# A change to a kernel

A Trainium2 kernel in raw Bass for eight cores. Each change is traced through the code before it is run; then its result is given, and at the end why.

## The inputs

From the reference program:

~~~python
kernel_name = 'mk_conv_seq_d2_conv_nchw512_594d44'
~~~

The reference program's inputs, by name, type and shape, before any split over the cores:

~~~text
x: float32 [8, 512, 32, 32]
L0_conv_w_qkv: float32 [1536, 512]
L0_conv_w_proj: float32 [512, 512]
L0_conv_gamma: float32 [512]
L0_conv_beta: float32 [512]
L1_conv_norm_w: float32 [512]
L1_conv_norm_b: float32 [512]
L1_conv_qkv_w: float32 [1536, 512]
L1_conv_qkv_b: float32 [1536]
L1_conv_proj_w: float32 [512, 512]
L1_conv_proj_b: float32 [512]
~~~

## The kernel

This version passes the check below. Parts that the changes do not touch are left out, as marked.

~~~python
import math
from contextlib import ExitStack
import concourse.bass as bass
import concourse.mybir as mybir
import numpy as np
F32 = mybir.dt.float32
F16 = mybir.dt.float16
ALU = mybir.AluOpType
ACT = mybir.ActivationFunctionType
AX = mybir.AxisListType
CORES = 8
LAYERS = 2
P = 128
HALF = 64
COLS = 512
GROUP = 64
EPS = 1e-5
WEIGHT_SCALE = 16.0
SHIFT_UNIT = 1024.0
# ... lines 20 to 26 stand in the diff
A_SLOTS = ((15, 28), (13, 27), (13, 27))
SHIFT_A = (28, 28, 27)
TURN_SLOTS = (None, (14, 16), (13, 15), (10, 11))
V_SLOTS = ((16, 25), (16, 30), (18, 30))
LAST_V_SLOTS = (0, 5)
# ... lines 32 to 39 stand in the diff
QKV, PROJ = "qkv", "proj"
WEIGHT_SETS = (((0, 0), (QKV, 0, 2), (18, 20, 22, 24)), ((0, 1), (QKV, 0, 3), (3, 5, 7, 9)),
               ((0, 1), (QKV, 1, 0), (20, 22, 24, 26)), ((0, 2), (PROJ, 0), (4, 6, 22, 24)),
               ((0, 2), (QKV, 1, 1), (8, 10, 18, 20)), ((0, 3), (QKV, 1, 2), (7, 9, 11, 13)),
               ((1, 0), (QKV, 1, 3), (18, 20, 22, 24)), ((1, 2), (PROJ, 1), (4, 6, 22, 24)))
def spread(pieces, first, last):
    slots = last + 1 - first
    return {first + n: (-(-pieces * n // slots), -(-pieces * (n + 1) // slots)) for n in range(slots)}
def build_program():
    C, N = 512, 1024
    CT = C // P
    PAIRS = CT
    MT = N // P
    NH = N // COLS
    QT = COLS // P
    PW = 3 * P
    ATT = PAIRS * SLOTS
    UNITS = ATT // MT
# ... lines 58 to 62 left out
    assert (MT, NH, 2 * NH * MT) == (8, 2, SLOTS)
# ... lines 64 to 70 left out
    for L in range(LAYERS):
        items += [("v", L, 0, 1)]
        for p in range(PAIRS):
            if p < PAIRS - 1:
# ... lines 75 to 77 left out
            if p:
                items += [("turn", L, p - 1, half) for half in range(NH)]
            if p < PAIRS - 1:
                items += [("v", L, p + 1, half) for half in range(2 if p < PAIRS - 2 else 1)]
            if p == PAIRS - 1:
                items += [("part", L, ot, nh) for ot in range(CT) for nh in range(NH)]
        items += [("turn", L, PAIRS - 1, half) for half in range(NH)]
        items += [("final", L, ot, nh) for ot in range(CT) for nh in range(NH)]
    INDEX = {item: n for n, item in enumerate(items)}
# ... lines 87 to 96 stand in the diff
                if q < PAIRS:
                    maxima += [("max", L, q, h, nt, mh) for mh in range(2) for nt in range(MT)] + [("shift", L, q, h, 0)]
    MAX_INDEX = {m: n for n, m in enumerate(maxima)}
    SHIFTS = {m: n for n, m in enumerate(m for m in maxima if m[0] == "shift")}
    def side_slots(p):
        looks = p < PAIRS - 1
        maxes = {t: [] for t in range(SLOTS)}
        first, to = B_SLOTS[p]
# ... lines 105 to 109 left out
        if p == 0:
            first, to = OPEN_MAX_SLOTS
            for n, t in enumerate(range(first, to)):
                maxes[t].append(("max", 0, 0, MT - QT // 2 + n // 2, n % 2))
# ... lines 114 to 123 left out
        if p:
            for half, t in enumerate(TURN_SLOTS[p]):
                evict[t + 1].append(("turn", p - 1, half))
        def deal(its, size, first, last):
            pieces = [(it, k) for it in its for k in range(size)]
            for t, (k0, k1) in spread(len(pieces), first, last).items():
# ... lines 130 to 136 left out
        if p < PAIRS - 1:
            deal([("v", p + 1, half) for half in range(2 if p < PAIRS - 2 else 1)], 4 * 3 * CT, *V_SLOTS[p])
        if p == PAIRS - 1:
            deal([("v", p, 1)], 4 * 3 * CT, *LAST_V_SLOTS)
            deal([("part", ot, nh) for ot in range(CT) for nh in range(NH)], 3 * (CT - 1), *PART_SLOTS)
        return maxes, products, evict
    SIDE = [side_slots(p) for p in range(PAIRS)]
# ... lines 144 to 156 stand in the diff
    in_time = [((QKV, 0, p), k) for p in range(2) for k in range(CT)] + [WEIGHTS[at] for at in sorted(WEIGHTS)]
    W_DONE = {it: n + 1 for n, it in enumerate(in_time)}
    with ExitStack() as ctx:
        def sb(name, shape, dt):
            return ctx.enter_context(nc.sbuf_tensor(name, shape, dt))
        def bank(name):
            return ctx.enter_context(nc.psum_tensor(name, [P, COLS], F32))
        def sem(name):
            return ctx.enter_context(nc.semaphore(name))
# ... lines 166 to 169 left out
        x_f32 = sb("x_f32", [P, CT, N], F32)
        x_hi = sb("x_hi", [P, CT, N], F16)
        x_lo = sb("x_lo", [P, CT, N], F16)
# ... lines 173 to 186 left out
        open_whole = {it: o_hi_f32[:, n * COLS:(n + 1) * COLS] for n, it in enumerate((Q0, Q1, K0, K1))}
# ... lines 188 to 200 left out
        recip = sb("recip", [P, 2, QT], F32)
# ... lines 202 to 212 left out
        tmp = [sb(f"tmp{n}", [P, CT], F32) for n in range(2)]
        delta = sb("delta", [P, CT], F32)
        res_bias = sb("res_bias", [P, CT], F32)
        minus_half = sb("minus_half", [P, CT], F32)
        s_bank = [bank("s_bank0"), bank("s_bank1")]
        m_bank = [bank("m_bank0"), bank("m_bank1")]
        o_bank = [bank("o_bank0"), bank("o_bank1")]
        g_bank = [bank("g_bank0"), bank("g_bank1")]
        open_bank = {Q0: o_bank[0], Q1: o_bank[1], K0: g_bank[0], K1: g_bank[1], "v": s_bank[1]}
        x_loaded = [sem(f"x_loaded{k}") for k in range(CT)]
        w_loaded = [sem(f"w_loaded{k}") for k in range(CT)]
        pair_loaded = [sem(f"pair_loaded{p}") for p in range(1, PAIRS)]
        next_loaded = [sem(f"next_loaded{n}") for n in range(2)]
        proj_loaded, params_loaded = sem("proj_loaded"), sem("params_loaded")
        const_step, const_ready, params_ready = sem("const_step"), sem("const_ready"), sem("params_ready")
        w_high, w_low, x_high, x_low = sem("w_high"), sem("w_low"), sem("x_high"), sem("x_low")
        x_low_pool = sem("x_low_pool")
        open_made, open_act, open_low, open_rest = sem("open_made"), sem("open_act"), sem("open_low"), sem("open_rest")
        g_made, g_high, g_free, g_free_act = sem("g_made"), sem("g_high"), sem("g_free"), sem("g_free_act")
        q_copied = [sem(f"q_copied{h}") for h in range(2)]
        k_copied = [sem(f"k_copied{h}") for h in range(2)]
        max_made, max_read = sem("max_made"), sem("max_read")
        rows_joined = sem("rows_joined")
        shift_placed = [sem("shift_placed0"), sem("shift_placed1")]
        late_shift_placed = sem("late_shift_placed")
        s_made, p_made, p_rest, p_rest_last = sem("s_made"), sem("p_made"), sem("p_rest"), sem("p_rest_last")
        o_made, o_recip, o_read = sem("o_made"), sem("o_recip"), sem("o_read")
        links = sem("links")
        y_made, x1_made, h_made = sem("y_made"), sem("x1_made"), sem("h_made")
        squared, x_squared, x_summed = sem("squared"), sem("x_squared"), sem("x_summed")
        xy_made, xy_summed, xy_own = sem("xy_made"), sem("xy_summed"), sem("xy_own")
        sums_ready = sem("sums_ready")
        mean_made = [sem(f"mean_made{n}") for n in range(2)]
        var_ready = [sem(f"var_ready{n}") for n in range(2)]
        rstd_ready = [sem(f"rstd_ready{n}") for n in range(2)]
        norm_ready = sem("norm_ready")
        out_ready, stored = sem("out_ready"), sem("stored")
        block = ctx.enter_context(nc.Block())
        def own(h):
            return slice(h * HALF, (h + 1) * HALF)
        def shift_row(h):
            return HALF if h == 0 else 0
        def half_cols(nh):
            return slice(nh * COLS, (nh + 1) * COLS)
        def bank_of(item):
            return g_bank[INDEX[item] % 2]
        def free(item):
            return (g_free_act, ACT_FREES[item] + 1) if item[0] == "part" else (g_free, DVE_FREES[item] + 1)
# ... lines 261 to 265 left out
        def pair_cols(p):
            return slice(p * PW, (p + 1) * PW)
        def proj_cols(ot):
            return slice(3 * C + ot * P, 3 * C + (ot + 1) * P)
        def qkv_cols(p, which):
            return slice(p * PW + which * P, p * PW + (which + 1) * P)
# ... lines 272 to 279 stand in the diff
            return w[:, k, pair_cols(name[2])], stage(*name[1:])[:, k, :]
        def open_part(it):
            return "qk".index(it[0]), it[1]
        @block.sync
        def _(sp):
            def copy_q(L, p, h):
                sp.dma_start(q_a[own(1 - h), p % 2, h, :], q_a[own(h), p % 2, h, :]).then_inc(q_copied[h], 16)
            def copy_k(L, p, h):
                sp.dma_start(k_b[own(h), p % 2, h, :], k_a[own(h), p % 2, h, :]).then_inc(k_copied[h], 16)
            def place_shift(L, p, h, part=None):
                n = MAX_INDEX[("shift", L, p, h, part or 0)]
                sp.wait_ge(max_read, n + 1)
                r, (t0, t1), slot = shift_row(h), (0, MT), h
                if part is not None:
                    t0, t1, slot = part * QT, (part + 1) * QT, 2 * part
                row = q_b[r:r + 1, p % 2, h, t0 * P:t1 * P].rearrange("o (a n) -> o a n", a=t1 - t0)
                done = late_shift_placed if part == 1 else shift_placed[h]
                sp.dma_start(row, shift_rows[0:t1 - t0, slot, :]).then_inc(done, 16)
            def open_layer(L):
                for what, h in ((K1, 0), (K1, 1), (Q1, 0), (Q1, 1)):
                    sp.wait_ge(open_act, L * ACTS + OPEN_ACT[("high", what, h)] + 1)
# ... lines 301 to 306 stand in the diff
                k = 2 * part
                sp.dma_start(proj_in[:, :, :], w_proj[L][k * P:(k + 2) * P, :].rearrange("(k p) n -> p k n", p=P))\
                    .then_inc(proj_loaded, 16)
            def load_next(p, before):
                sp.wait_ge(w_low, W_DONE[before, CT - 1])
                sp.dma_start(stage(1, p), w_qkv[1][:, pair_cols(p)].rearrange("(k p) n -> p k n", p=P))\
                    .then_inc(next_loaded[p % 2], 16)
            def attend(L):
                for p in range(PAIRS):
                    if p < PAIRS - 1:
                        sp.wait_ge(g_high, HIGHS[("qk", L, p + 1, 1)] + 1)
# ... lines 318 to 320 left out
                    if p < PAIRS - 1:
                        sp.wait_ge(g_high, HIGHS[("qk", L, p + 1, 3)] + 1)
                        for h in range(2):
                            copy_k(L, p + 1, h)
                    if L == 0 and p == 0:
                        load_next(0, (QKV, 0, 0))
                        load_next(1, (QKV, 0, 1))
                    if L == 0 and p > 1:
                        load_next(p, (QKV, 1, p - 2))
                    if L == 1 and p == 0:
                        load_proj(1, 0)
                    if p == 2:
                        load_proj(L, 1)
                    if p < PAIRS - 1:
# ... lines 335 to 341 stand in the diff
                    .then_inc(pair_loaded[p - 1], 16)
            load_proj(0, 0)
            open_layer(0)
            attend(0)
            open_layer(1)
            attend(1)
            for n in range(CT * NH):
                ot, nh = n // NH, n % NH
                sp.wait_ge(out_ready, n + 1)
                sp.dma_start(out[ot * P:(ot + 1) * P, half_cols(nh)], y[:, ot, half_cols(nh)]).then_inc(stored, 16)
            sp.wait_ge(stored, 16 * CT * NH)
        @block.gpsimd
        def _(pool):
# ... lines 355 to 365 left out
            for g in range(P // GROUP):
                area = slice(g * GROUP, (g + 1) * GROUP)
                step(pool.memset(group_mean[area, area], 1.0 / (GROUP * N)))
            step(pool.memset(minus_half[:, :], -0.5))
            for st in range(2):
                for h in range(2):
                    r = shift_row(h)
                    step(pool.memset(k_b[own(1 - h), st, h, :], 0.0))
                    step(pool.memset(k_b[r:r + 1, st, h, :], SHIFT_UNIT))
                    step(pool.memset(q_b[own(1 - h), st, h, :], 0.0))
                step(pool.memset(v[:, st, :, :, HALF:HALF + 1], 1.0))
                pool.engine_nop().then_inc(const_ready, 1)
            def low_parts(L):
                for j in range(POOL_RESTS):
                    u, mt = (2 * j) // MT, (2 * j) % MT
                    pool.wait_ge(p_made, L * ATT + 2 * j + 2)
                    pool.tensor_tensor(p_lo[:, u % 2, mt:mt + 2, :],
                                       p_f32[:, j % RING, :].rearrange("p (t n) -> p t n", t=2),
                                       p_hi[:, u % 2, mt:mt + 2, :], ALU.subtract).then_inc(p_rest, 1)
            def open_layer(L):
                for n, it in enumerate(open_rests):
                    what = it if it == "v" else it[0]
                    if n:
                        pool.wait_ge(open_rest, L * RESTS + n)
                    pool.wait_ge(open_act, L * ACTS + max(OPEN_ACT[("whole", what)],
                                                          OPEN_ACT[("high", "v") if it == "v" else ("high", *it)]) + 1)
                    if it == "v":
                        ins = pool.tensor_tensor(v[:, 0, 0:QT, :, VL:VL + HALF],
                                                 open_whole["v"].rearrange("p (m h d) -> p m h d", m=QT, h=2),
                                                 v[:, 0, 0:QT, :, 0:HALF], ALU.subtract)
                    else:
                        (which, nh), h = open_part(what), it[1]
                        upper, lower, rows = ((q_a, q_b, own(h)), (k_a, k_a, own(1 - h)))[which]
                        ins = pool.tensor_tensor(lower[rows, 0, h, half_cols(nh)], open_whole[what][own(h), :],
                                                 upper[own(h), 0, h, half_cols(nh)], ALU.subtract)
                    ins.then_inc(open_rest, 1)
                pool.wait_ge(open_rest, (L + 1) * RESTS)
            def root(n):
                pool.wait_ge(var_ready[n], 1)
                pool.tensor_tensor(rstd[n][:, :], var[n][:, :], minus_half[:, :], ALU.pow).then_inc(rstd_ready[n], 1)
            def x_times_y(ot):
                pool.wait_ge(y_made, NH * (ot + 1))
# ... lines 408 to 414 stand in the diff
            pool.wait_ge(p_rest, POOL_RESTS)
            for ot in range(CT - 1):
                x_times_y(ot)
            for n in range(2):
                root(n)
# ... lines 420 to 424 left out
        def _(pe):
            def qkv_terms(p, which, k, cols):
                wh, wl = w_hi[:, k, qkv_cols(p, which)], w_lo[:, k, qkv_cols(p, which)]
                return [(wh, x_hi[:, k, cols]), (wh, x_lo[:, k, cols]), (wl, x_hi[:, k, cols])]
            def v_terms(p, mt):
                rows, terms = slice(mt * P, (mt + 1) * P), []
                for k in range(CT):
                    wh, wl = w_hi[:, k, qkv_cols(p, 2)], w_lo[:, k, qkv_cols(p, 2)]
                    terms += [(x_hi[:, k, rows], wh), (x_hi[:, k, rows], wl), (x_lo[:, k, rows], wh)]
                return terms
            def proj_terms(ot, nh, c0, c1):
                cols, terms = half_cols(nh), []
                for c in range(c0, c1):
                    wh, wl = w_hi[:, c, proj_cols(ot)], w_lo[:, c, proj_cols(ot)]
                    terms += [(wh, o_hi[:, c, cols]), (wh, o_lo[:, c, cols]), (wl, o_hi[:, c, cols])]
                return terms
# ... lines 441 to 444 left out
            def products(item, k0=0, k1=None):
# ... lines 446 to 448 left out
                if what == "qk":
                    terms = [t for k in range(CT) for t in qkv_terms(a, b // 2, k, half_cols(b % 2))]
                elif what == "v":
                    terms = [t for j in range(4) for t in v_terms(a, 4 * b + j)]
                    areas = [g[:, j * P:(j + 1) * P] for j in range(4)]
                else:
                    terms = proj_terms(a, b, *((0, CT - 1) if what == "part" else (CT - 1, CT)))
                run = len(terms) // len(areas)
                k1 = len(terms) if k1 is None else k1
                if k0 == 0:
                    claim(item)
                for k in range(k0, k1):
                    last = pe.matmul(areas[k // run], *terms[k], start=(k % run == 0), stop=(k % run == run - 1))
                if k1 == len(terms):
                    last.then_inc(g_made, 1)
            def maximum(item):
                what, L, p, h, *rest = item
                n = MAX_INDEX[item]
                if n >= 2:
                    pe.wait_ge(max_read, n - 1)
                m = m_bank[n % 2]
                if what == "shift":
                    pe.wait_ge(rows_joined, SHIFTS[item] + 1)
# ... lines 472 to 478 stand in the diff
                item = ("turn", L, p, half)
                claim(item)
                pe.wait_ge(o_read, L * UNITS + 4 * p + 3 + half)
                g = bank_of(item)
                for j in range(QT):
                    last = pe.transpose(g[:, j * P:(j + 1) * P], o_pair[:, half * QT + j, :], ident[:, :])
                last.then_inc(g_made, 1)
            def scores(L, T):
                p, h, nh, mt = T // SLOTS, (T % SLOTS) // (NH * MT), (T // MT) % NH, T % MT
                st, s, G = p % 2, s_bank[T % 2], L * ATT + T
                if T == 0:
                    pe.wait_ge(open_low, (L + 1) * LOWS)
                if T == 1:
                    pe.wait_ge(open_act, (L + 1) * ACTS)
                if G >= 2:
                    pe.wait_ge(p_made, G - 1)
                if T % (NH * MT) == 0:
                    pe.wait_ge(shift_placed[h], 16 * (L * PAIRS + p + 1))
                for g, t in ((0, 0), (1, 0 if p else QK_FIRST[0] - 1)):
                    if T % SLOTS == t:
                        pe.wait_ge(q_copied[g], 16 * (L * PAIRS + p + 1))
                        pe.wait_ge(k_copied[g], 16 * (L * PAIRS + p + 1))
                if T == MT:
                    pe.wait_ge(late_shift_placed, 16 * (L + 1))
                    pe.wait_ge(open_rest, L * RESTS + OPEN_REST[(Q1, 0)] + 1)
                if T == NH * MT:
                    pe.wait_ge(open_rest, (L + 1) * RESTS)
                keys = slice(mt * P, (mt + 1) * P)
                pe.matmul(s[:, :], k_a[:, st, h, keys], q_a[:, st, h, half_cols(nh)], start=True, stop=False)
                pe.matmul(s[:, :], k_b[:, st, h, keys], q_b[:, st, h, half_cols(nh)], start=False, stop=True)\
                    .then_inc(s_made, 1)
            def weighted_sum(L, u, q):
                p, h, buf = u // 4, (u // 2) % 2, u % 2
                st, o, U = p % 2, o_bank[buf], L * UNITS + u
                if q == 0:
# ... lines 514 to 516 left out
                    if u == 0:
                        pe.wait_ge(open_rest, L * RESTS + OPEN_REST["v"] + 1)
# ... lines 519 to 521 left out
                for mt in range(MT):
# ... lines 523 to 525 left out
                    last = pe.matmul(o[:, c:c + HALF + 1], lo, v[:, st, mt, h, 0:HALF + 1], start=False,
                                     stop=(mt == MT - 1))
                if q == QT - 1:
                    last.then_inc(o_made, 1)
            def last_sum(L, mt):
                p, u = PAIRS - 1, UNITS - 1
# ... lines 532 to 538 left out
                for q in range(QT):
                    c, first, last = q * (HALF + 1), mt == 0 and q == 0, mt == MT - 1 and q == QT - 1
# ... lines 541 to 545 left out
                    ins = pe.matmul(o[:, c:c + HALF + 1], lo, v[:, st, mt, h, 0:HALF + 1], start=False, stop=last,
# ... lines 547 to 549 left out
            def open_products(L, it, k):
                which, nh = open_part(it)
                terms = qkv_terms(0, which, k, half_cols(nh))
                for n, term in enumerate(terms):
                    last = pe.matmul(open_bank[it][:, :], *term, start=(k == 0 and n == 0),
                                     stop=(k == CT - 1 and n == len(terms) - 1))
                if k == CT - 1:
                    last.then_inc(open_made, 1)
# ... lines 558 to 585 stand in the diff
                products(("v", L, 0, 1), 0, size // 2)
                pe.wait_ge(const_ready, 1)
                maximum(("shift", L, 0, 0, 0))
# ... lines 589 to 595 stand in the diff
                for p in range(PAIRS):
                    maxes, side, _ = SIDE[p]
                    for t in range(SLOTS):
                        T = p * SLOTS + t
                        scores(L, T)
                        for m in maxes[t]:
# ... lines 602 to 607 stand in the diff
                        if p and t in TURN_SLOTS[p]:
                            turn(L, p - 1, TURN_SLOTS[p].index(t))
                        for it, k0, k1 in side[t]:
                            if it == ("qk", 1, 0) and k0 == 0 and L == 0:
                                pe.wait_ge(const_ready, 2)
                            if it[0] == "qk" and it[2] == 0 and k0 == 0:
                                pe.wait_ge(w_low, W_DONE[(QKV, L, it[1]), CT - 1])
                            if it == ("part", 0, 0) and k0 == 0:
                                pe.wait_ge(w_low, W_DONE[(PROJ, L), CT - 1])
                                pe.wait_ge(*free(("turn", L, PAIRS - 2, 1)))
# ... lines 618 to 620 left out
                        if p == PAIRS - 1:
                            for mt in LAST_SUM_SLOTS.get(t, ()):
                                last_sum(L, mt)
            def close(L):
                turn(L, PAIRS - 1, 0)
                for mt in range(1 + max(LAST_SUM_SLOTS[SLOTS - 1]), MT):
                    last_sum(L, mt)
                turn(L, PAIRS - 1, 1)
            def final(L, ot):
                for nh in range(NH):
                    if ot == 0:
                        pe.wait_ge(*free(("turn", L, PAIRS - 1, nh)))
                    products(("final", L, ot, nh))
# ... lines 634 to 657 left out
        def _(act):
            def weights_high(name, k):
                target, source = weight_parts(name, k, w_hi)
                act.activation(target, source, ACT.Copy, scale=WEIGHT_SCALE).then_inc(w_high, 1)
# ... lines 662 to 670 left out
            def open_layer(L):
                for n, (what, it, *h) in enumerate(open_acts):
                    if L == 0 and n in OPEN_WEIGHT_ACTS:
                        later_weights((QKV, 0, 1), OPEN_WEIGHT_ACTS[n])
                    act.wait_ge(open_made, L * len(OPEN_MADE) + OPEN_MADE[it] + 1)
                    source = open_bank[it]
                    if it == "v":
                        target = open_whole["v"] if what == "whole" else v[:, 0, 0:QT, :, 0:HALF]
                        if what == "high":
                            source = source[:, :].rearrange("p (m h d) -> p m h d", m=QT, h=2)
                        else:
                            source = source[:, :]
                        ins = act.activation(target, source, ACT.Copy)
                    else:
                        which, nh = open_part(it)
                        rows = own(h[0]) if h else slice(0, P) if it == Q1 else own(1)
                        target = (q_a, k_a)[which][rows, 0, h[0], half_cols(nh)] if h else open_whole[it][rows, :]
                        ins = act.activation(target, source[rows, :], ACT.Identity, bias=bias(L, which * CT, rows))
                    ins.then_inc(open_act, 1)
                evict(("v", L, 0, 1))
            def evict(item):
                what, L, a, b = item
                act.wait_ge(g_made, INDEX[item] + 1)
                g, cols = bank_of(item), half_cols(b % 2)
                if what == "qk":
                    which, st = b // 2, a % 2
                    for h in range(2):
                        last = act.activation((q_a, k_a)[which][own(h), st, h, cols], g[own(h), :], ACT.Identity,
                                              bias=bias(L, which * CT + a, own(h)))
                    last.then_inc(g_high, 1)
                elif what == "v":
                    act.activation(v[:, a % 2, 4 * b:4 * b + 4, :, 0:HALF],
                                   g[:, :].rearrange("p (m h d) -> p m h d", m=4, h=2), ACT.Copy).then_inc(g_high, 1)
                elif what == "turn":
                    act.activation(o_hi[:, a, cols], g[:, :], ACT.Identity, bias=bias(L, 2 * CT + a)).then_inc(g_high, 1)
                else:
                    if L == 0:
                        act.wait_ge(x_squared, a + 1)
                    act.activation(y[:, a, cols], g[:, :], ACT.Identity, scale=UNSCALE,
                                   bias=res_bias[:, a:a + 1] if L else no_bias[:, :]).then_inc(g_free_act, 1)
            def exps(L, T):
# ... lines 712 to 718 left out
                act.activation(p_f32[:, j % RING, half_cols(T % 2)], s[:, :], ACT.Exp, scale=EXP_SCALE)
                act.activation(p_hi[:, u % 2, T % MT, :], s[:, :], ACT.Exp, scale=EXP_SCALE).then_inc(p_made, 1)
            def squares_of_x(k):
                act.activation(y[:, k, :], x_f32[:, k, :], ACT.Square, accum_out=x_sums[:, 1, k:k + 1])\
                    .then_inc(x_squared, 1)
            def attend(L):
                for p in range(PAIRS):
# ... lines 726 to 734 left out
            def close(L):
                evict(("turn", L, PAIRS - 1, 0))
                evict(("turn", L, PAIRS - 1, 1))
            def squares_of_y(ot):
                act.wait_ge(y_made, NH * (ot + 1))
                act.activation(squares[:, ot, :], y[:, ot, :], ACT.Square, accum_out=sums0[:, 1, ot:ot + 1])\
                    .then_inc(squared, 1)
            def sum_of_xy(ot):
                act.wait_ge(xy_made, ot + 1)
                act.activation(squares[:, CT + ot, :], xy[:, ot, :], ACT.Copy, accum_out=xy_sum[:, ot:ot + 1])\
                    .then_inc(xy_summed, 1)
            def x_round(k):
                act.wait_ge(norm_ready, 1)
# ... lines 748 to 758 stand in the diff
            close(0)
            squares_of_y(0)
            squares_of_y(1)
            sum_of_xy(0)
            squares_of_y(2)
            squares_of_y(3)
# ... lines 765 to 773 left out
        def _(dve):
            def weights_low(name, k):
                high, source = weight_parts(name, k, w_hi)
                target, _ = weight_parts(name, k, w_lo)
                dve.wait_ge(w_high, W_DONE[name, k])
                dve.scalar_tensor_tensor(out=target, in0=source, scalar=WEIGHT_SCALE, in1=high, op0=ALU.mult,
                                         op1=ALU.subtract).then_inc(w_low, 1)
            def qk_low(L, p, which, nh, h, source):
                upper, lower, rows = ((q_a, q_b, own(h)), (k_a, k_a, own(1 - h)))[which]
                c, cols = which * CT + p, half_cols(nh)
                return dve.scalar_tensor_tensor(out=lower[rows, p % 2, h, cols], in0=source[own(h), :],
                                                scalar=bias(L, c, own(h)), in1=upper[own(h), p % 2, h, cols],
                                                op0=ALU.add, op1=ALU.subtract)
            def v_low(p, half, source):
                return dve.tensor_tensor(v[:, p % 2, 4 * half:4 * half + 4, :, VL:VL + HALF],
                                         source[:, :].rearrange("p (m h d) -> p m h d", m=4, h=2),
                                         v[:, p % 2, 4 * half:4 * half + 4, :, 0:HALF], ALU.subtract)
            def evict(item):
                what, L, a, b = item
                g, cols = bank_of(item), half_cols(b % 2)
                if what == "part":
                    if L:
                        dve.wait_ge(g_free_act, ACT_FREES[item] + 1)
                        dve.tensor_tensor(y[:, a, cols], y[:, a, cols], x_f32[:, a, cols], ALU.add).then_inc(y_made, 1)
                    return
                dve.wait_ge(g_high, HIGHS[item] + 1)
                if what == "qk":
                    for h in range(2):
                        last = qk_low(L, a, b // 2, b % 2, h, g)
                elif what == "v":
                    last = v_low(a, b, g)
                else:
                    last = dve.scalar_tensor_tensor(out=o_lo[:, a, cols], in0=g[:, :], scalar=bias(L, 2 * CT + a),
                                                    in1=o_hi[:, a, cols], op0=ALU.add, op1=ALU.subtract)
                last.then_inc(g_free, 1)
            def read_maximum(item):
                what, L, p, h, *rest = item
                n = MAX_INDEX[item]
                dve.wait_ge(max_made, n + 1)
                m = m_bank[n % 2]
                if what == "shift":
                    tiles, slot = (MT, h) if p or h else (QT, 2 * rest[0])
                    dve.tensor_scalar(shift_rows[0:tiles, slot, :], m[0:tiles, 0:P], -1.0 / SHIFT_UNIT, SHIFT_BONUS,
                                      ALU.mult, ALU.add).then_inc(max_read, 1)
                else:
                    nt, mh = rest
                    dve.tensor_reduce(maxes[:, h, mh, nt:nt + 1], m[:, :], AX.X, ALU.max).then_inc(max_read, 1)
            def join_rows(item):
                _, L, p, h, part = item
                t = slice(0, MT) if p or h else slice(part * QT, (part + 1) * QT)
                target = row_max if p or h else row_max[:, 0:QT]
# ... lines 825 to 827 left out
            def divide(L, u):
                h, nh, U, p = (u // 2) % 2, u % 2, L * UNITS + u, u // 4
                dve.wait_ge(o_made, U + 1)
                if u % 4 == 0 and U:
                    dve.wait_ge(g_made, INDEX[("turn", L, p - 1, 1) if p else ("turn", L - 1, PAIRS - 1, 1)] + 1)
                o = o_bank[u % 2][:, 0:QT * (HALF + 1)].rearrange("p (q d) -> p q d", d=HALF + 1)
                dve.reciprocal(recip[:, u % 2, :], o[:, :, HALF]).then_inc(o_recip, 1)
                dve.wait_ge(o_recip, U + 1)
# ... lines 836 to 853 stand in the diff
                    maxes_at, _, evictions = SIDE[p]
                    for t in range(SLOTS):
                        T = p * SLOTS + t
                        if T == OPEN_MAX_SLOTS[1]:
                            join_rows(("shift", L, 0, 0, 1))
                        if t == SHIFT_B[p]:
                            join_rows(("shift", L, p, 1, 0))
                        if p < PAIRS - 1 and t == SHIFT_A[p]:
                            join_rows(("shift", L, p + 1, 0, 0))
                        for m in maxes_at[t]:
                            read_maximum(of_layer(L, m))
# ... lines 865 to 868 left out
                        if L == 0 and p == X_SUM_PAIR and t in X_SUM_SLOTS:
                            k = X_SUM_SLOTS[t]
                            dve.tensor_reduce(x_sums[:, 0, k:k + 1], x_f32[:, k, :], AX.X, ALU.add).then_inc(x_summed, 1)
                        if (L, p, t - 1) in WEIGHTS:
                            weights_low(*WEIGHTS[L, p, t - 1])
            def last_rest(L, T):
                u, j = T // MT, T // 2
                dve.wait_ge(p_made, L * ATT + T + 1)
                dve.tensor_tensor(p_lo[:, u % 2, T % MT, :], p_f32[:, j % RING, half_cols(T % 2)],
                                  p_hi[:, u % 2, T % MT, :], ALU.subtract).then_inc(p_rest_last, 1)
            def close(L):
# ... lines 880 to 883 left out
                evict(("turn", L, PAIRS - 1, 0))
                evict(("turn", L, PAIRS - 1, 1))
# ... lines 886 to 891 left out
            def final(L, ot, nh):
                item, cols = ("final", L, ot, nh), half_cols(nh)
                dve.wait_ge(g_made, INDEX[item] + 1)
                if nh == 0:
                    dve.wait_ge(g_free_act, ACT_FREES[("part", L, ot, 1)] + 1)
                    if L:
                        dve.wait_ge(y_made, CT * NH + NH * (ot + 1))
                if L == 0:
                    ins = dve.scalar_tensor_tensor(out=y[:, ot, cols], in0=bank_of(item)[:, :], scalar=UNSCALE,
                                                   in1=y[:, ot, cols], op0=ALU.mult, op1=ALU.add,
                                                   accum_out=sums0[:, 2 * nh, ot:ot + 1])
                    ins.then_inc(g_free, 1)
                    dve.engine_nop().then_inc(y_made, 1)
                else:
                    ins = dve.scalar_tensor_tensor(out=y[:, ot, cols], in0=bank_of(item)[:, :], scalar=UNSCALE,
                                                   in1=y[:, ot, cols], op0=ALU.mult, op1=ALU.add)
                    ins.then_inc(out_ready, 1)
                    dve.engine_nop().then_inc(g_free, 1)
            def variance(n):
# ... lines 911 to 914 left out
                dve.scalar_tensor_tensor(out=var[n][:, :], in0=mean[n][:, 1, :], scalar=EPS, in1=square[n][:, :],
                                         op0=ALU.add, op1=ALU.subtract).then_inc(var_ready[n], 1)
            def sum_of_xy(ot):
                dve.wait_ge(y_made, NH * (ot + 1))
                dve.scalar_tensor_tensor(out=squares[:, CT + ot, :], in0=y[:, ot, :], scalar=1.0, in1=x_f32[:, ot, :],
                                         op0=ALU.mult, op1=ALU.mult, accum_out=xy_sum[:, ot:ot + 1])
                dve.engine_nop().then_inc(xy_own, 1)
            def factors0():
# ... lines 923 to 929 left out
                dve.wait_ge(y_made, NH * CT)
# ... lines 931 to 936 left out
                link(dve.tensor_tensor(off, offset[0][:, :], t, ALU.subtract),
# ... lines 938 to 946 left out
            def residual(ot):
                dve.scalar_tensor_tensor(out=x_f32[:, ot, :], in0=y[:, ot, :], scalar=norm_a[0][:, ot:ot + 1],
                                         in1=x_f32[:, ot, :], op0=ALU.mult, op1=ALU.add).then_inc(x1_made, 1)
            def factors1():
                a = norm_a[1][:, :]
                ins = dve.tensor_tensor(delta[:, :], mean[1][:, 0, :], norm_b[0][:, :], ALU.subtract)
# ... lines 953 to 955 left out
                link(dve.tensor_tensor(norm_b[1][:, :], offset[1][:, :], tmp[1][:, :], ALU.subtract))
                dve.engine_nop().then_inc(norm_ready, 1)
            def normalise(ot):
                dve.wait_ge(x1_made, ot + 1)
                dve.tensor_scalar(h_f32[:, ot, :], x_f32[:, ot, :], norm_a[1][:, ot:ot + 1], norm_b[1][:, ot:ot + 1],
# ... lines 961 to 972 stand in the diff
            open_layer(0)
            attend(0)
            close(0)
            for n in range(NH * CT):
                final(0, n // NH, n % NH)
# ... lines 978 to 995 left out
            for ot in range(CT):
                for nh in range(NH):
                    final(1, ot, nh)
# ... lines 999 to 1021 left out
~~~

## The check

Each version is built for the chip and then run in the instruction-level simulator with its race detector on. The run must end, and the outputs must be finite and agree with the reference within bounds. A version can fail by a data race, a semaphore race, a deadlock, NaN or inf, wrong values, a read of memory that it has not written, or a refusal by the build. The simulator fills memory that was never written with NaN and refuses most reads of bytes that still belong to an earlier tile.

## Change 1, to the kernel above

~~~diff
--- before.py
+++ after.py
@@ -20,7 +20,6 @@
 HEADROOM = 256.0
 SLOTS = 32
 QK_FIRST = (3, 1, 1)
-OPEN_V_FROM = 2
 OPEN_MAX_SLOTS = (0, 4)
 B_SLOTS = ((5, 12), (1, 12), (0, 12), (0, 10))
 SHIFT_B = (12, 12, 12, 12)
@@ -32,8 +31,8 @@
 PART_SLOTS = (13, 28)
 SUM_SLOTS = {2: 0, 3: 1, 5: 2, 7: 3}
 LAST_SUM_SLOTS = {29: (0,), 30: (1,), 31: (2, 3)}
-OPEN_WEIGHT_ACTS = {8: 0, 9: 1, 10: 2, 12: 3}
-OPEN_WEIGHT_MAXIMA = {1: 0, 3: 1, 5: 2, 7: 3}
+OPEN_WEIGHT_ACTS = {6: 0, 8: 1, 11: 2, 13: 3}
+OPEN_WEIGHT_MAXIMA = {3: 0, 8: 1, 9: 2, 10: 3}
 X_SUM_PAIR = 3
 X_SUM_SLOTS = {18: 0, 20: 1, 22: 2, 24: 3}
 X_SQUARE_SLOTS = {13: 0, 17: 1, 21: 2, 25: 3}
@@ -87,10 +86,12 @@
     DVE_FREES = {item: n for n, item in enumerate(i for i in items if i[0] != "part")}
     ACT_FREES = {item: n for n, item in enumerate(i for i in items if i[0] == "part")}
     HIGHS = {item: n for n, item in enumerate(i for i in items if i[0] in ("qk", "v", "turn"))}
+    OPEN_MAXIMA = ([(nt, mh) for mh in range(2) for nt in range(QT)],
+                   [(nt, mh) for nt in range(QT, MT) for mh in range(2)])
     maxima = []
     for L in range(LAYERS):
         for part in range(2):
-            maxima += [("max", L, 0, 0, nt, mh) for nt in range(part * QT, (part + 1) * QT) for mh in range(2)]
+            maxima += [("max", L, 0, 0, nt, mh) for nt, mh in OPEN_MAXIMA[part]]
             maxima += [("shift", L, 0, 0, part)]
         for p in range(PAIRS):
             for q, h in ((p, 1), (p + 1, 0)):
@@ -144,13 +145,13 @@
     def of_layer(L, it):
         return (it[0], L, *it[1:])
     Q0, Q1, K0, K1 = ("q", 0), ("q", 1), ("k", 0), ("k", 1)
-    OPEN_MADE = {it: n for n, it in enumerate([Q0, K0, K1, Q1, "v"])}
-    open_acts = [("high", Q0, 0), ("high", K0, 0), ("high", K1, 0), ("high", K0, 1), ("high", K1, 1),
-                 ("whole", K0), ("whole", K1), ("high", Q0, 1), ("whole", Q0), ("high", Q1, 0), ("whole", Q1),
-                 ("high", Q1, 1), ("high", "v"), ("whole", "v")]
+    OPEN_MADE = {it: n for n, it in enumerate([Q0, K0, "v", K1, Q1])}
+    open_acts = [("high", Q0, 0), ("high", K0, 0), ("high", K0, 1), ("high", Q0, 1), ("whole", K0), ("high", "v"),
+                 ("high", K1, 0), ("whole", Q0), ("high", K1, 1), ("whole", K1), ("whole", "v"), ("high", Q1, 0),
+                 ("high", Q1, 1), ("whole", Q1)]
     OPEN_ACT = {it: n for n, it in enumerate(open_acts)}
     open_lows = [(Q0, 0), (K0, 0), (K1, 0)]
-    open_rests = [(K0, 1), (K1, 1), (Q0, 1), (Q1, 0), (Q1, 1), "v"]
+    open_rests = [(K0, 1), (Q0, 1), (K1, 1), "v", (Q1, 0), (Q1, 1)]
     OPEN_REST = {it: n for n, it in enumerate(open_rests)}
     ACTS, LOWS, RESTS = len(open_acts), len(open_lows), len(open_rests)
     WEIGHTS = {(*at, t): (name, k) for at, name, slots in WEIGHT_SETS for k, t in enumerate(slots)}
@@ -272,8 +273,10 @@
         def bias(L, column, rows=slice(0, P)):
             return qkv_bias[rows, column:column + 1] if L else no_bias[rows, :]
         POOL_RESTS = ATT // 2 - 1
-        def x_split(L, k):
-            return {0: (x_low, k + 1), 1: (x_low, CT + 1 + k // 2) if k in (0, CT - 1) else (x_low_pool, k)}[L]
+        def x_split(L, k, nh):
+            if L == 0:
+                return x_low, nh * CT + k + 1
+            return (x_low, NH * CT + 1 + k // 2) if k in (0, CT - 1) else (x_low_pool, k)
         def weight_parts(name, k, w):
             if name[0] == PROJ:
                 return w[:, k, 3 * C:4 * C], proj_in[:, k % 2, :]
@@ -301,6 +304,8 @@
                     (copy_k if what == K1 else copy_q)(L, 0, h)
                 place_shift(L, 0, 0, 0)
                 place_shift(L, 0, 0, 1)
+            def load_x(k, nh):
+                sp.dma_start(x_f32[:, k, half_cols(nh)], x[k * P:(k + 1) * P, half_cols(nh)]).then_inc(x_loaded[k], 16)
             def load_proj(L, part):
                 if part or L:
                     sp.wait_ge(w_low, W_DONE[(PROJ, L if part else L - 1), 1 if part else CT - 1])
@@ -335,7 +340,9 @@
                         place_shift(L, p + 1, 0)
             for k in range(CT):
                 sp.dma_start(stage(0, 0)[:, k, :], w_qkv[0][k * P:(k + 1) * P, pair_cols(0)]).then_inc(w_loaded[k], 16)
-                sp.dma_start(x_f32[:, k, :], x[k * P:(k + 1) * P, :]).then_inc(x_loaded[k], 16)
+                load_x(k, 0)
+            for k in range(CT):
+                load_x(k, 1)
             sp.dma_start(params[:, :], params_dram).then_inc(params_loaded, 16)
             for p in range(1, PAIRS):
                 sp.dma_start(stage(0, p), w_qkv[0][:, pair_cols(p)].rearrange("(k p) n -> p k n", p=P))\
@@ -408,7 +415,7 @@
                 pool.tensor_tensor(xy[:, ot, :], x_f32[:, ot, :], y[:, ot, :], ALU.mult).then_inc(xy_made, 1)
             def x_rest(k):
                 pool.wait_ge(h_made, k + 1)
-                pool.wait_ge(x_high, CT + k + 1)
+                pool.wait_ge(x_high, NH * CT + k + 1)
                 pool.tensor_tensor(x_lo[:, k, :], h_f32[:, k, :], x_hi[:, k, :], ALU.subtract).then_inc(x_low_pool, 1)
             open_layer(0)
             low_parts(0)
@@ -472,7 +479,7 @@
                     pe.transpose(m[:, 0:P], full_rows, ident).then_inc(max_made, 1)
                 else:
                     nt, mh = rest
-                    rows = slice(0, P) if p else own(h)
+                    rows = slice(0, P) if p or h else own(h)
                     pe.matmul(m[:, :], q_a[rows, p % 2, h, nt * P:(nt + 1) * P], k_a[rows, p % 2, h, half_cols(mh)],
                               start=True, stop=True).then_inc(max_made, 1)
             def turn(L, p, half):
@@ -558,28 +565,34 @@
             def open_layer(L):
                 for k in range(CT):
                     pe.wait_ge(w_low, W_DONE[(QKV, L, 0), k])
-                    pe.wait_ge(*x_split(L, k))
+                    pe.wait_ge(*x_split(L, k, 0))
                     if k == 0 and L:
                         pe.wait_ge(o_read, L * UNITS)
                         pe.wait_ge(*free(("final", L - 1, CT - 1, NH - 1)))
-                    for it in (Q0, K0, K1):
+                    for it in (Q0, K0):
                         open_products(L, it, k)
-                pe.wait_ge(open_act, L * ACTS + OPEN_ACT[("high", K1, 0)] + 1)
                 if L:
                     pe.wait_ge(p_made, L * ATT)
                 terms = [t for j in range(QT) for t in v_terms(0, j)]
-                run, done = len(terms) // QT, 0
-                for n in range(2 * QT):
-                    maximum(("max", L, 0, 0, n // 2, n % 2))
-                    if n < CT:
-                        open_products(L, Q1, n)
-                    for k in range(len(terms) * max(0, n + 1 - OPEN_V_FROM) // (2 * QT - OPEN_V_FROM)):
-                        if k < done:
-                            continue
-                        c, done = k // run, k + 1
-                        last = pe.matmul(open_bank["v"][:, c * P:(c + 1) * P], *terms[k], start=(k % run == 0),
-                                         stop=(k % run == run - 1))
+                run = len(terms) // QT
+                for k, term in enumerate(terms):
+                    c = k // run
+                    last = pe.matmul(open_bank["v"][:, c * P:(c + 1) * P], *term, start=(k % run == 0),
+                                     stop=(k % run == run - 1))
                 last.then_inc(open_made, 1)
+                for k in range(CT):
+                    pe.wait_ge(*x_split(L, k, 1))
+                    open_products(L, K1, k)
+                    if k == 0:
+                        pe.wait_ge(open_act, L * ACTS + OPEN_ACT[("high", K0, 0)] + 1)
+                    maximum(("max", L, 0, 0, *OPEN_MAXIMA[0][k]))
+                for k in range(CT):
+                    open_products(L, Q1, k)
+                    if k == 1:
+                        pe.wait_ge(open_act, L * ACTS + OPEN_ACT[("high", K1, 0)] + 1)
+                    if k:
+                        maximum(("max", L, 0, 0, *OPEN_MAXIMA[0][QT + k - 1]))
+                maximum(("max", L, 0, 0, *OPEN_MAXIMA[0][2 * QT - 1]))
                 pe.wait_ge(open_act, L * ACTS + OPEN_ACT[("whole", K1)] + 1)
                 pe.wait_ge(open_low, (L + 1) * LOWS)
                 size = len(terms)
@@ -589,7 +602,7 @@
                 pe.wait_ge(open_act, L * ACTS + OPEN_ACT[("high", Q1, 0)] + 1)
                 rest = range(2 * QT, 2 * MT - OPEN_MAX_SLOTS[1])
                 for n in rest:
-                    maximum(("max", L, 0, 0, n // 2, n % 2))
+                    maximum(("max", L, 0, 0, *OPEN_MAXIMA[1][n - 2 * QT]))
                     a = size // 2 + (n - rest.start) * (size // 2) // len(rest)
                     products(("v", L, 0, 1), a, size // 2 + (n + 1 - rest.start) * (size // 2) // len(rest))
             def attend(L):
@@ -602,6 +615,9 @@
                             if m == ("max", p + 1, 0, 0, 0):
                                 pe.wait_ge(q_copied[0], 16 * (L * PAIRS + p + 2))
                                 pe.wait_ge(*free(("qk", L, p + 1, 2)))
+                            if m == ("max", 0, 1, 0, 0):
+                                pe.wait_ge(open_rest, L * RESTS + OPEN_REST[(K1, 1)] + 1)
+                                pe.wait_ge(q_copied[1], 16 * (L * PAIRS + 1))
                             if m == ("max", p + 1, 0, 0, 1):
                                 pe.wait_ge(*free(("qk", L, p + 1, 3)))
                             maximum(of_layer(L, m))
@@ -748,11 +764,15 @@
                 act.wait_ge(x1_made, k + 1)
                 act.activation(x_hi[:, k, :], x_f32[:, k, :], ACT.Identity, scale=norm_a[1][:, k:k + 1],
                                bias=norm_b[1][:, k:k + 1]).then_inc(x_high, 1)
+            def split_x(k, nh):
+                act.wait_ge(x_loaded[k], 16 * (nh + 1))
+                act.activation(x_hi[:, k, half_cols(nh)], x_f32[:, k, half_cols(nh)], ACT.Copy).then_inc(x_high, 1)
             for k in range(CT):
                 act.wait_ge(w_loaded[k], 16)
                 weights_high((QKV, 0, 0), k)
-                act.wait_ge(x_loaded[k], 16)
-                act.activation(x_hi[:, k, :], x_f32[:, k, :], ACT.Copy).then_inc(x_high, 1)
+                split_x(k, 0)
+            for k in range(CT):
+                split_x(k, 1)
             act.wait_ge(const_ready, 1)
             open_layer(0)
             attend(0)
@@ -836,18 +856,24 @@
                 dve.tensor_tensor(o_pair[:, nh * QT:(nh + 1) * QT, own(h)], o[:, :, 0:HALF],
                                   recip[:, u % 2, :].unsqueeze(2).to_broadcast([P, QT, HALF]), ALU.mult)\
                     .then_inc(o_read, 1)
+            def low(L, it, h):
+                dve.wait_ge(open_act, L * ACTS + OPEN_ACT[("high", it, h)] + 1)
+                qk_low(L, 0, *open_part(it), h, open_bank[it]).then_inc(open_low, 1)
             def open_layer(L):
-                for it, h in open_lows:
-                    dve.wait_ge(open_act, L * ACTS + OPEN_ACT[("high", it, h)] + 1)
-                    qk_low(L, 0, *open_part(it), h, open_bank[it]).then_inc(open_low, 1)
-                for n in range(2 * QT):
-                    read_maximum(("max", L, 0, 0, n // 2, n % 2))
+                for it, h in open_lows[0:2]:
+                    low(L, it, h)
+                for n, (nt, mh) in enumerate(OPEN_MAXIMA[0]):
+                    if n == QT:
+                        low(L, *open_lows[2])
+                    read_maximum(("max", L, 0, 0, nt, mh))
                     if L == 0 and n in OPEN_WEIGHT_MAXIMA:
                         weights_low((QKV, 0, 1), OPEN_WEIGHT_MAXIMA[n])
                 join_rows(("shift", L, 0, 0, 0))
                 read_maximum(("shift", L, 0, 0, 0))
                 for n in range(2 * QT, 2 * MT - OPEN_MAX_SLOTS[1]):
-                    read_maximum(("max", L, 0, 0, n // 2, n % 2))
+                    read_maximum(("max", L, 0, 0, *OPEN_MAXIMA[1][n - 2 * QT]))
+                    if L == 0 and n in OPEN_WEIGHT_MAXIMA:
+                        weights_low((QKV, 0, 1), OPEN_WEIGHT_MAXIMA[n])
                 evict(("v", L, 0, 1))
             def attend(L):
                 for p in range(PAIRS):
@@ -961,12 +987,17 @@
                                   ALU.mult, ALU.add).then_inc(h_made, 1)
             def x_rest(k):
                 dve.wait_ge(h_made, k + 1)
-                dve.wait_ge(x_high, CT + k + 1)
+                dve.wait_ge(x_high, NH * CT + k + 1)
                 dve.tensor_tensor(x_lo[:, k, :], h_f32[:, k, :], x_hi[:, k, :], ALU.subtract).then_inc(x_low, 1)
+            def x_rest_half(k, nh):
+                cols = half_cols(nh)
+                dve.wait_ge(x_high, nh * CT + k + 1)
+                dve.tensor_tensor(x_lo[:, k, cols], x_f32[:, k, cols], x_hi[:, k, cols], ALU.subtract).then_inc(x_low, 1)
             for k in range(CT):
                 weights_low((QKV, 0, 0), k)
-                dve.wait_ge(x_high, k + 1)
-                dve.tensor_tensor(x_lo[:, k, :], x_f32[:, k, :], x_hi[:, k, :], ALU.subtract).then_inc(x_low, 1)
+                x_rest_half(k, 0)
+            for k in range(CT):
+                x_rest_half(k, 1)
             dve.wait_ge(const_ready, 1)
             dve.wait_ge(params_loaded, 16)
             dve.tensor_scalar(qkv_bias, qkv_bias, WEIGHT_SCALE, None, ALU.mult).then_inc(params_ready, 1)
~~~

### Trace

1. The hunks, in order.
 - Constants: `OPEN_V_FROM` goes; `OPEN_WEIGHT_ACTS` and `OPEN_WEIGHT_MAXIMA` change.
 - `OPEN_MAXIMA`: new order of the opening maxima, hence of `MAX_INDEX` and the `m_bank` turns.
 - `OPEN_MADE`, `open_acts`, `open_rests`: reordered; semaphores `open_made`, `open_act`, `open_rest`.
 - `x_split` takes `nh`; counts on `x_low`.
 - SP: `load_x(k, nh)` loads x in two halves; `x_loaded[k]` now gets two increments of 16.
 - Pool `x_rest`: waits `x_high` at `NH * CT + k + 1`.
 - PE `maximum`: h = 1 of pair 0 contracts all 128 partitions of `q_a`, `k_a`.
 - PE `open_layer`: order Q0/K0, v, K1, Q1 with maxima between; banks o, g, s_bank[1], m.
 - PE `attend`: two waits before `("max", 0, 1, 0, 0)`.
 - ACT: `split_x` per half; DVE: `low`, `open_layer`, `x_rest_half`.

2. `x_low` and `x_high` counts. DVE makes `x_low` 1..4 for half 0 and 5..8 for half 1. `x_split(0, 3, 0)` is 4 and `x_split(0, 0, 1)` is 5: right. In layer 1, k=0 waits 9 and k=3 waits 10, from the two DVE `x_rest` calls that the old formula also counted. `x_high` reaches 8 in the opening, so `NH * CT + k + 1` = 9..12 is right.

3. Opening bank order. PE finishes Q0, K0, v, K1, Q1, which is `OPEN_MADE` 0..4. The opening v reads `x_hi[:, k, rows]` for mt 0..3, columns 0..511, so half 0 is enough. K1 waits `x_split(L, k, 1)`, and Q1 follows K1 on the PE. In layer 1, v enters s_bank[1] after `pe.wait_ge(p_made, L * ATT)`; o and g banks are covered by `o_read` and the last `final` wait at k == 0. These close.

4. Opening maxima. `OPEN_MAXIMA[0]` is (0,0),(1,0),(2,0),(3,0),(0,1)...(3,1). The first, after K1 with k=0, needs Q0 and K0 high for h=0: open_act indices 0 and 1; the PE waits for count 2. Number 4 is the first with mh=1, issued at Q1 k=1 after the wait for `("high", K1, 0)`, index 6. The last four of part 1 are (6,0),(6,1),(7,0),(7,1), which match `MT - QT // 2 + n // 2, n % 2` in slots 0..3. PE and DVE agree on the order.

5. Could this cycle? DVE reads maxima 0..3, and at n=3 `weights_low` for k=0 waits for the weight that ACT makes before its act 6. ACT gets there after act 5, `("high", "v")`, which needs open_made 3; the PE made v before any maximum. DVE at n=4 runs `low(K1, 0)`, needing act 6 and hence K1. The PE reaches K1's last product with maxima 0..2 issued; maximum 2 waits `max_read` 1, which DVE gives after the two first lows. No cycle. At n=8 DVE needs weight 1, from before act 8. At n=9 and n=10 it needs weights 2 and 3, before acts 11 and 13; acts 11 and 12 need Q1, complete on the PE before its shift. Each is reached. The body of `later_weights` is left out.

6. Bank reuse before `products(("v", L, 0, 1), ...)`. The PE waits for act 9, `("whole", K1)`, and `open_low` 3. By act 9 the K0 acts 1, 2, 4 and K1 acts 6, 8, 9 are done, and the two DVE lows of K0 and K1 are counted. Either g bank is free. s_bank[1] is protected at T = 1 by the wait for all `ACTS`.

7. Full rows for h=1. `q_a[0:128, 0, 1]` holds q high on own(1) and its DMA copy on own(0); `k_a` holds k high on own(1) and the Pool's rest on own(0). The added wait reaches `OPEN_REST[(K1, 1)] + 1` = 3, and Pool waits between its rests, so (K0,1) is included. The `q_copied[1]` wait is for 16·(4L+1). That copy waits for `("high", Q1, 1)`, act 12, which follows Q0's act 3, so both halves are copied. The new operand bytes are written first and the product is still of q with k. Closes.

8. The rest order. `OPEN_REST["v"]` is 3, `(Q1, 0)` is 4; the waits use the table. Pool waits the maximum of the whole and high acts for each item, so (Q0,1) waits act 7 and v waits act 10. `low_parts` follows `RESTS`. The location of `open_whole["v"]` is in a left-out line, so aliasing with it cannot be judged.

9. The loads. SP issues for k=0..3: `stage` rows, then `load_x(k, 0)`; then `load_x(k, 1)` for k=0..3. Both halves of one k carry `.then_inc(x_loaded[k], 16)`, with no SP wait between them. ACT waits `act.wait_ge(x_loaded[k], 16 * (nh + 1))`: 16 for half 0, 32 for half 1.
 Is the value 16 certain to mean that half 0 has landed? For k=0 the second DMA is issued six DMAs after the first: `load_x(0, 0)`, then stage and x of k=1, 2, 3, then `load_x(0, 1)`. Nothing ties it to completion of the first, nor to ACT having passed its wait for 16. For k=3 they are four apart, with only the half-1 loads of k=0..2 between.
 The Trainium skill's page "DMA: Bandwidth & Descriptors" states that a DMA's 16 is a sum of engine completions, that completion is not FIFO per issuing engine, and that a wait on a shared semaphore can pass early when a later DMA's increments fill the count; it asks for one semaphore per in-flight slot. With 14 engines of half 0 and 2 engines of half 1 counted, 16 is met and `split_x(k, 0)` reads columns still in flight.

10. Could another edge hold it? Each transfer spans 128 partitions and uses all 16 engines, and on one engine the strongly ordered increment follows earlier writes. That orders one engine's pair, not different engines: one engine may finish both halves while another has finished neither. ACT's preceding wait is on `w_loaded[k]`, a different DMA, issued before `load_x(k, 0)`. No edge orders the two increments, so the wait for 16 can be met by different increments. In the code before the change, `x_loaded[k]` had one DMA.

11. Other DMA semaphores for comparison. `stored` is waited only at its full total. `next_loaded` alternates over two semaphores, and a slot is reused only after `w_low` of its former user. `late_shift_placed` is apart from `shift_placed[0]` for the two shift copies of `open_layer`. The shared `x_loaded[k]` is the only partial wait over two in-flight DMAs in the printed lines.

12. Ranking. Steps 2 to 8 found no cycle, stale operand or bank conflict. Step 9 gives an unordered pair of increments behind the first x wait on ACT, independent of the data. The early read that follows depends on schedule, while the ambiguous wait is there on every schedule. The forecast is a semaphore race on `x_loaded[k]`; the remaining doubt is whether the race detector takes one queue's DMAs as ordered.

Verdict before the run: it fails with a semaphore race (chance of passing: 14 in 100).

### Result

The version failed with a semaphore race.

~~~text
SemaphoreRace: Activation (I-6673) waits for semaphore $100 x_loaded0 >= 16, which can be met by SP (I-47) (incremented it to 16) and also by SP (I-54) (incremented it to 32): on hardware the wait may pass after either.
~~~

## Trying a fix

Step 9 already found this fault. SP (I-47) and SP (I-54) are likely `load_x(0, 0)` and `load_x(0, 1)`, raising x_loaded0 to 16 and 32; Activation (I-6673) waits for 16 in `split_x(0, 0)`. Each half needs its own semaphore for every k, keeping both loads in flight.

~~~diff
--- before.py
+++ after.py
@@ -222,4 +222,5 @@
         open_bank = {Q0: o_bank[0], Q1: o_bank[1], K0: g_bank[0], K1: g_bank[1], "v": s_bank[1]}
         x_loaded = [sem(f"x_loaded{k}") for k in range(CT)]
+        x_late_loaded = [sem(f"x_late_loaded{k}") for k in range(CT)]
         w_loaded = [sem(f"w_loaded{k}") for k in range(CT)]
         pair_loaded = [sem(f"pair_loaded{p}") for p in range(1, PAIRS)]
@@ -306,5 +307,6 @@
                 place_shift(L, 0, 0, 1)
             def load_x(k, nh):
-                sp.dma_start(x_f32[:, k, half_cols(nh)], x[k * P:(k + 1) * P, half_cols(nh)]).then_inc(x_loaded[k], 16)
+                done = x_late_loaded[k] if nh else x_loaded[k]
+                sp.dma_start(x_f32[:, k, half_cols(nh)], x[k * P:(k + 1) * P, half_cols(nh)]).then_inc(done, 16)
             def load_proj(L, part):
                 if part or L:
@@ -766,5 +768,5 @@
                                bias=norm_b[1][:, k:k + 1]).then_inc(x_high, 1)
             def split_x(k, nh):
-                act.wait_ge(x_loaded[k], 16 * (nh + 1))
+                act.wait_ge(x_late_loaded[k] if nh else x_loaded[k], 16)
                 act.activation(x_hi[:, k, half_cols(nh)], x_f32[:, k, half_cols(nh)], ACT.Copy).then_inc(x_high, 1)
             for k in range(CT):
~~~

Each wait for 16 now has exactly one DMA that can meet it, for all four k and both halves, so the reported race closes. Four more semaphores stay within the 256 on the core, of which some are reserved. The remaining risk is a second fault hidden by the first: the reordered opening, the full-row maxima, or a left-out line that still takes `x_loaded[k]` at 16 for the whole of x. Steps 2 to 8 hold on the printed lines, so a pass is more likely. Chance of passing: 80 in 100.

The patched version passed the check.

The pass confirms the fault of step 9 and the patch cures it. All four k have a semaphore per half, so each wait for 16 has one possible producer. No order is added, both halves may still be in flight together, and the reordered opening stays. Nothing is given up beyond four semaphores, and the printed lines show no other place to mend. The patched version was not run on a chip.

## Why change 1 failed

The Trainium skill's page "DMA: Bandwidth & Descriptors" gives the rule: completion is not FIFO per issuing engine, and two DMAs in flight on one semaphore can fill a wait early. Before change 1 each k had one x load, so nothing else could meet its wait. The page reports stale partitions on trn2 from this sharing, so a chip could be harmed too: `split_x(k, 0)` could round columns not yet landed. That harm was not run here.

The trace in hindsight. Step 9 decided it, and step 10 closed the escape: no edge orders the two increments. One count in step 9 is wrong. Between `load_x(0, 0)` and `load_x(0, 1)` stand the stage and x loads of k = 1, 2, 3, which are six, so the second is the seventh DMA after the first, not "issued six DMAs after the first". For k=3, "four apart" with three in between is right.

The result settles step 12's doubt for this case: the detector does not take the increments of these two DMAs of one queue as ordered. Step 5 rested partly on the left-out body of `later_weights`, and step 8 left the placing of `open_whole["v"]` open. The patched version keeps the reordered opening, so the check found no fault in either place in that version.

To carry over. When two DMAs can be in flight together, as when one load is split in two, check whether both increment one semaphore while a wait asks for less than their total; such a wait does not identify which of them has landed.
